# A change to a kernel

A Trainium2 kernel in raw Bass. Each change is traced through the code before it is run; then its result is given, and at the end why.

## The inputs

The reference program's inputs, by name, type and shape:

~~~text
x: float32 [1250, 768]
src: int32 [40000]
dst: int32 [40000]
edge_type_3: int32 [40000]
node_type_3: int32 [1250]
L0_gnn_node_emb: float32 [3, 128]
L0_gnn_w_rel1: float32 [3, 896, 896]
L0_gnn_w_root1: float32 [896, 896]
L0_gnn_b1: float32 [896]
L0_gnn_w_rel2: float32 [3, 896, 768]
L0_gnn_w_root2: float32 [896, 768]
L0_gnn_b2: float32 [768]
L0_gnn_w_rel3: float32 [3, 768, 768]
L0_gnn_w_root3: float32 [768, 768]
L0_gnn_b3: float32 [768]
L0_ffn_router_w: float32 [768, 8]
L0_ffn_wi: float32 [8, 768, 384]
L0_ffn_wo: float32 [8, 384, 768]
L1_gnn_W: float32 [768, 768]
L1_gnn_b: float32 [768]
L1_ffn_norm1_w: float32 [768]
L1_ffn_norm1_b: float32 [768]
L1_ffn_qkv_w: float32 [2304, 768]
L1_ffn_qkv_b: float32 [2304]
L1_ffn_proj_w: float32 [768, 768]
L1_ffn_proj_b: float32 [768]
L1_ffn_norm2_w: float32 [768]
L1_ffn_norm2_b: float32 [768]
L1_ffn_w_gate: float32 [768, 8]
L1_ffn_W1: float32 [8, 768, 384]
L1_ffn_b1: float32 [8, 384]
L1_ffn_W2: float32 [8, 384, 768]
L1_ffn_b2: float32 [8, 768]
~~~

## The kernel

This version passes the check below. Parts that the changes do not touch are left out, as marked.

~~~python
from contextlib import ExitStack
import concourse.bass as bass
from concourse import mybir
F32, F16 = mybir.dt.float32, mybir.dt.float16
I32, U32, U16 = mybir.dt.int32, mybir.dt.uint32, mybir.dt.uint16
ALU = mybir.AluOpType
ACT = mybir.ActivationFunctionType
AX_X = mybir.AxisListType.X
N = 1250
TP = 125
NT = N // TP
D = 768
KD = D // 128
NREL = 3
EP = 125
NBUCKET = NREL * NT
EXPERTS = 8
HID = 384
KH = HID // 128
# ... lines 20 to 24 left out
TYPE_ROWS = 35
NODE_COLS = ((0, 418), (418, 416), (834, 416))
BANKS3 = ((0, 512), (512, 512), (1024, 226))
# ... lines 28 to 33 stand in the diff
PARTS = 16 * len(SPREAD)
HALF = N // 2
# ... lines 36 to 41 left out
def build(nc, a, out):
    E = a["src"].shape[0]
    EJ = E // EP
# ... lines 45 to 47 left out
    with ctx:
        sems = {}
        def sem(name):
            if name not in sems:
                sems[name] = ctx.enter_context(nc.semaphore(name))
            return sems[name]
        def sb(name, shape, dt=F32, scope=ctx):
            return scope.enter_context(nc.sbuf_tensor(name, shape, dt))
        ident = sb("ident", [128, 128])
# ... lines 57 to 61 left out
        rstd = sb("rstd", [128, NT])
# ... lines 63 to 70 stand in the diff
        ones_col = sb("ones_col", [128, 2], F16)
        eye8 = sb("eye8", [128, EXPERTS])
# ... lines 73 to 75 left out
        top_idx_f = sb("top_idx_f", [128, NT, 8])
        logit = sb("logit", [128, NT, EXPERTS])
        row_max = sb("row_max", [128, 2, NT], F16)
        soft = sb("soft", [128, NT, EXPERTS])
        share = sb("share", [128, 4, NT])
# ... lines 81 to 91 left out
        mt = ExitStack()
# ... lines 93 to 100 left out
        chosen16 = sb("chosen16", [128, NT, EXPERTS], F16, mt)
        expert_slot = sb("expert_slot", [128, NT, EXPERTS], F32, mt)
# ... lines 103 to 117 stand in the diff
        mt.close()
        hT_hi = sb("hT_hi", [128, 7, N], F16)
        hT_lo = sb("hT_lo", [128, 7, N], F16)
        hT_hi_flat, hT_lo_flat = (t[:, :, :].rearrange("p k n -> p (k n)") for t in (hT_hi, hT_lo))
        acc = sb("acc", [128, NT, 896])
# ... lines 123 to 129 left out
        onehot.close()
        y = ExitStack()
# ... lines 132 to 138 stand in the diff
        src1 = sb("src1", [128, EJ], F32, edge)
        perm_tile = sb("perm_tile", [128, PERM_RING, ETILES + 1], F16, edge)
# ... lines 141 to 143 left out
        early_rows = [[sb(f"early_{q}{r}", [128, NT, 448], F16, early) for q in ("hi", "lo")] for r in range(NREL - 1)]
# ... lines 145 to 147 left out
        early_rows.append([sb(f"early_{q}2", [128, NT, 448], F16, early) for q in ("hi", "lo")])
# ... lines 149 to 155 left out
        kind = sb("kind", [128, EJ], F32, edge)
# ... lines 157 to 171 left out
        lane_i = sb("lane_i", [128, EJ], I32, edge)
        tile_i = sb("tile_i", [128, EJ], I32, edge)
# ... lines 174 to 180 stand in the diff
        stage = sb("stage", [128, 2, D], F32, e0)
# ... lines 182 to 188 stand in the diff
        packed_rows = sb("packed_rows", [128, 3, 2, D], F16, e1)
# ... lines 190 to 197 stand in the diff
        gcn_stage = sb("gcn_stage", [128, 2, D], F32, e2)
        e2.close()
# ... lines 200 to 222 left out
        ot_hi = sb("ot_hi", [128, N], F16, at)
# ... lines 224 to 235 stand in the diff
            pieces.append((src, k, cols, done, value))
# ... lines 237 to 258 left out
        def w_of(g):
            _, k, cols, _, _ = pieces[g]
# ... lines 261 to 264 left out
        def row(reg3, i, lo, hi, parts=TP):
            return reg3[:parts, bass.ds(i, 1), lo:hi].rearrange("p o n -> p (o n)")
        def cols(t2, start, n, parts=128):
            return t2[:parts, bass.ds(start, n)]
        def spread(eng, dst, src, name):
            for lo, hi in SPREAD:
                eng.dma_start(dst(lo, hi), src(lo, hi)).then_inc(sem(name), 16)
# ... lines 272 to 274 left out
        def node_view(v):
            v = v.rearrange("(t p) d -> p t d", p=TP)
            return lambda lo, hi: v[lo:hi]
# ... lines 278 to 324 left out
        def nth(tag):
            return {"m0": 1, "m1": 2}[tag]
# ... lines 327 to 333 left out
        def _(sp):
# ... lines 335 to 348 left out
            def load_experts(tag, split, region, value):
                w1, w2 = expert_weights[tag]
                for x in range(EXPERTS):
                    if x:
                        sp.wait_ge(sem("w1_split"), 3 * (block_of(tag) + x))
                    else:
                        sp.wait_ge(sem("w_split"), split)
                    sp.dma_start(wraw[:, 0:KD * HID].rearrange("p (k n) -> p k n", k=KD),
                                 w1[x].rearrange("(k p) n -> p k n", p=128)).then_inc(sem("w1_in"), 16)
                    if x == 0:
                        for m in range(NT):
                            sp.wait_ge(sem("pack_low"), NT * nth(tag) - NT + m + 1)
# ... lines 361 to 363 left out
                        sp.wait_ge(sem(region), value)
                    else:
# ... lines 366 to 381 stand in the diff
            load_experts("m1", len(pieces), "pr_free", 4 + 2 * NT * 6)
        @block.gpsimd
        def _(pool):
            pool.iota(pidx[:, 0:1], [[0, 1]], base=0, channel_multiplier=1,
                      allow_small_or_imprecise_dtypes=True).then_inc(sem("iota_ready"), 1)
            pool.iota(iota_n[:, :], [[1, N]], base=0, channel_multiplier=0,
# ... lines 388 to 400 stand in the diff
            def split_to(last):
                while split[0] <= min(last, len(pieces) - 1):
# ... lines 403 to 412 left out
                    pool.tensor_tensor(lo, raw, hi, ALU.subtract).then_inc(sem("w_split"), 1)
# ... lines 414 to 422 left out
            for m in range(NT):
                pool.wait_ge(sem("variance"), 1 + powers("n1") + m)
# ... lines 425 to 437 stand in the diff
                pool.nop().then_inc(sem(f"{tag}_out_free"), 2)
# ... lines 439 to 448 left out
                for t in range(SLOT_TILES[tag]):
                    if t + 2 < TABLE_COLS[tag]:
                        gather(t + 2)
                    if t:
                        pool.wait_ge(sem(f"{tag}_scattered"), 16 * t)
                        pool.nop().then_inc(sem(f"{tag}_out_free"), 1)
# ... lines 455 to 457 left out
                    if tag == "m0":
                        pool.indirect_dma_start(moe_dram[tag][:, :], rows_of_tile, out_ring[:, t % 2, :], None
# ... lines 460 to 466 stand in the diff
            move_rows("m0")
# ... lines 468 to 479 left out
            split_to(proj_pieces[0])
# ... lines 481 to 486 stand in the diff
            act.dma_start(qk_bias[:, :], a["qk_b"]).then_inc(sem("consts_in"), 16)
            act.dma_start(b1_cols[:, :], a["b1x"]).then_inc(sem("consts_in"), 16)
            act.dma_start(router32[:, :, :], a["router"].rearrange("(k p) n -> p k n", p=128)).then_inc(sem("consts_in"), 16)
            act.dma_start(root_raw[:, :], a["root1"][D:896, :]).then_inc(sem("types_in"), 16)
# ... lines 491 to 501 stand in the diff
                    act.wait_ge(sem("t_full"), turned_before(tag) + job + 1)
# ... lines 503 to 505 left out
            def transposed(tag, K, func, pack=None, staged_rows=None, also=lambda m: None):
                for m in range(NT):
                    if pack:
                        act.wait_ge(sem("staged"), staged_before(tag) + m + 1)
                        if m >= 3:
                            act.wait_ge(sem(f"{pack}_rows_out{m % 3}"), PARTS * (m // 3))
# ... lines 512 to 590 left out
            def adjacency(first, last):
                with act.Fori(first, last) as bq:
                    for q in range(4):
                        act.wait_ge(sem("adj_full"), 4 * bq + q + 1)
                        act.activation(row(adj, 2 * bq + q // 2, HALF * (q % 2), HALF * (q % 2 + 1)),
                                       ps[:TP, 2 * q:2 * q + 2, :].rearrange("p a b -> p (a b)")[:, :HALF],
                                       ACT.Copy).then_inc(sem("adj_free"), 1)
            adjacency(0, 9)
# ... lines 599 to 604 stand in the diff
                transposed(f"t{L}", LAYERS[L][0], ACT.Relu)
                relational(L)
            def split_high(tag, x, parts):
                for i in parts:
# ... lines 609 to 613 left out
                    act.activation(hi[:, x % 2, c], raw[:, c], ACT.Copy).then_inc(sem(f"{name}_high"), 1)
            def tokens_high(tag, t):
                act.wait_ge(sem(f"{tag}_turned"), t + 1)
                act.activation(gt_hi[:, :, :].rearrange("p k n -> p (k n)"),
# ... lines 618 to 626 stand in the diff
                    for hc in range(KH):
                        act.wait_ge(sem(f"{tag}_h_full"), KH * t + hc + 1)
                        p = ps[:, 6 + hc % 2, 0:128]
                        if tag == "m0":
                            act.activation(ht_hi[:, hc, :], p, ACT.Relu).then_inc(sem("m0_h_high"), 1)
                        else:
                            b = b1_cols[:, x * KH + hc:x * KH + hc + 1]
                            act.activation(gelu32[:, hc, :], p, ACT.Gelu, bias=b)
                            act.activation(ht_hi[:, hc, :], p, ACT.Gelu, bias=b).then_inc(sem("m1_h_high"), 1)
                        if hc < 2:
                            nxt(hc)
                    tokens_high(tag, t + 1)
                    nxt(2)
                    act.wait_ge(sem(f"{tag}_o_full"), 2 * t + 1)
                    act.wait_ge(sem(f"{tag}_out_free"), t + 1)
                    act.activation(row(out_ring, t % 2, 0, 384, 128), ps[:, 4, 0:384], ACT.Copy,
                                   scale=slot_gate[:, bass.ds(t, 1)]).then_inc(sem(f"{tag}_o_left"), 1)
                    nxt(3, 4, 5)
                for x in range(EXPERTS):
                    lo = act.value_load(expert_start_i[0:1, x:x + 1], min_val=0, max_val=SLOT_TILES[tag])
                    hi = act.value_load(expert_start_i[0:1, x + 1:x + 2], min_val=1, max_val=SLOT_TILES[tag])
                    with act.Fori(lo, lo + 1) as t:
                        if x + 1 < EXPERTS:
                            tile(x, t, lambda *parts: split_high(tag, x + 1, parts))
                        else:
                            tile(x, t)
                    with act.If(lo + 1 < hi):
                        with act.Fori(lo + 1, hi) as t:
                            tile(x, t)
                act.wait_ge(sem(f"{tag}_o_left"), hi + 1)
                act.nop().then_inc(sem(f"{tag}_o_left"), SLOT_TILES[tag])
                act.wait_ge(sem(f"{tag}_scattered"), 16 * SLOT_TILES[tag])
                for h in range(2 if tag == "m0" else 0):
                    spread(act, lambda lo, hi: first_back[lo:hi, 5 * h:5 * h + 5, :],
                           node_view(moe_dram[tag][5 * h * TP:(5 * h + 5) * TP, :]), f"{tag}_back{h}")
# ... lines 662 to 665 left out
            act.activation(soft[:TP, :, :], logit[:TP, :, :], ACT.Exp).then_inc(sem("soft_exp"), 1)
# ... lines 667 to 679 stand in the diff
                act.activation(rows_hi[:TP, m, :], gcn_stage[:TP, m % 2, :], ACT.Copy).then_inc(sem("y_high"), 1)
            spread(act, lambda lo, hi: n1_w[lo:hi, :], all_rows(a["n1_w"]), "affine_in")
# ... lines 682 to 688 left out
            spread(act, lambda lo, hi: bias_b[lo:hi, 0:D], all_rows(a["v_b"]), "bias_in")
# ... lines 690 to 699 stand in the diff
                        m = 2 * i + u
                        act.wait_ge(sem("v_biased"), NT * c + m + 1)
                        act.activation(v_parts[:TP, bass.ds(m, 1), 6 * c:6 * c + 6, 0:HD].rearrange("p o h d -> p (o h) d"),
                                       p32_flat[:TP, 384 * u:384 * (u + 1)].rearrange("p (h d) -> p h d", d=HD),
                                       ACT.Copy).then_inc(sem("v_high"), 1)
            act.wait_ge(sem("v_low"), 2 + 2 * NT)
            spread(act, lambda lo, hi: bias_b[lo:hi, 0:D], all_rows(a["proj_b"]), "bias_in")
            act.nop().then_inc(sem("exp_done"), 5)
# ... lines 708 to 723 left out
            for j in range(HEADS // 2):
# ... lines 725 to 746 left out
                for t, (c0, w) in enumerate(((0, 500), (500, 500), (1000, 250))):
# ... lines 748 to 750 left out
                    act.activation(ot_hi[:, c0:c0 + w], ps[:, 5 + t, 0:w], ACT.Copy).then_inc(sem("ot_high"), 1)
# ... lines 752 to 757 left out
            transposed("n5", KD, ACT.Copy, "m1", stage)
# ... lines 759 to 769 stand in the diff
            act.wait_ge(sem("stored"), 16)
        @block.vector
        def _(dve):
            count = [0]
            def then(ins):
                count[0] += 1
                ins.then_inc(sem("dve_step"), 1)
                dve.wait_ge(sem("dve_step"), count[0])
            def signal(ins, name, value):
                ins.then_inc(sem(name), 1)
                dve.wait_ge(sem(name), value)
            def bcast(col, n):
                return col.to_broadcast([TP, NT, n])
# ... lines 783 to 789 stand in the diff
            dve.tensor_scalar(pick_col[:, :], iota_n[:, :184], 60.0, None, ALU.is_equal)
# ... lines 791 to 795 left out
            dve.wait_ge(sem("edges_in"), 3 * PARTS)
# ... lines 797 to 801 left out
            for b in range(HALVES):
                dve.tensor_scalar(mask[:EP, b, :], bucket[:EP, :], float(b), None, ALU.is_equal).then_inc(sem("masks"), 1)
# ... lines 804 to 835 left out
            def permute(j, k):
                dve.wait_ge(sem("perm_free"), j + 1)
                lane = cols(lane_f, j, 1, EP)
# ... lines 839 to 902 left out
            def types_low(n):
                dve.wait_ge(sem("type_high"), n + 1)
                low = type_part(n)[32:TYPE_ROWS]
# ... lines 906 to 927 left out
            def add_x(c, m):
                i = NT * c + m
                av = acc[:TP, m, 384 * c:384 * (c + 1)]
# ... lines 931 to 934 left out
            def last_rows():
                for i in range(NT + 3):
                    if i < NT:
                        av = acc[:TP, i, 384:D]
# ... lines 939 to 1057 left out
            dve.nop().then_inc(sem("ones_ready"), 1)
# ... lines 1059 to 1062 left out
            then(dve.scalar_tensor_tensor(inv_cnt[:TP, :, :], cnt, 1.0, inv_cnt[:TP, :, :], ALU.min, ALU.mult))
# ... lines 1064 to 1069 stand in the diff
                dve.wait_ge(sem("logits"), NT * nth(tag))
# ... lines 1071 to 1078 left out
            def slots(tag):
                picks = PICKS[tag]
# ... lines 1081 to 1085 left out
                if picks == 1:
                    signal(dve.tensor_copy(chosen16[:TP, :, :], chosen[:TP, 0, :, :]), "chosen", nth(tag))
# ... lines 1088 to 1093 stand in the diff
                then(dve.tensor_scalar(expert_tiles_i[:, :], expert_tiles_i[:, :], 7, None, ALU.arith_shift_right))
# ... lines 1095 to 1100 left out
                then(dve.tensor_scalar(expert_slot0[:, :], expert_start[:, 0:EXPERTS], 128.0, None, ALU.mult))
                for m in range(NT):
# ... lines 1103 to 1108 stand in the diff
                    s, tile, lane = (token_slot_i[:TP, i, c, :] for i in range(3))
# ... lines 1110 to 1126 stand in the diff
                    c = slice(D * (i % 3), D * (i % 3 + 1))
# ... lines 1128 to 1131 left out
            def tokens_low(tag, t):
                dve.wait_ge(sem(f"{tag}_turned"), t + 1)
                dve.tensor_copy(gt_lo[:, :, :].rearrange("p k n -> p (k n)"),
# ... lines 1135 to 1146 stand in the diff
                def tile(t, nxt=lambda *parts: None):
                    for hc in range(KH):
                        dve.wait_ge(sem(f"{tag}_h_high"), KH * t + hc + 1)
# ... lines 1150 to 1177 left out
                dve.nop().then_inc(sem(f"{tag}_o_right"), SLOT_TILES[tag])
            logits_in("m0")
            dve.tensor_tensor(logit[:TP, :, :], logit[:TP, :, :], top_val[:TP, :, 0:1].to_broadcast([TP, NT, EXPERTS]),
                              ALU.subtract).then_inc(sem("soft_in"), 1)
            dve.wait_ge(sem("soft_exp"), 1)
# ... lines 1183 to 1188 stand in the diff
                tiles = range(5 * h, 5 * h + 5)
                dve.wait_ge(sem(f"m0_back{h}"), PARTS)
                av = acc[:TP, 5 * h:5 * h + 5, 0:D]
# ... lines 1192 to 1230 left out
            def gcn_row(m):
                dve.wait_ge(sem("y_full"), 24 * NT + m + 1)
                for c in range(2):
                    av = acc[:TP, m, 384 * c:384 * (c + 1)]
# ... lines 1235 to 1288 left out
            dve.wait_ge(sem("x3_out"), 2 * PARTS)
# ... lines 1290 to 1311 left out
            def projected(j, ms):
                for m in ms:
                    for c in range(2):
                        dve.wait_ge(sem("pr_full"), 2 * NT * j + 2 * m + c + 1)
                        av = acc[:TP, m, 384 * c:384 * (c + 1)]
# ... lines 1317 to 1381 left out
            dve.tensor_tensor(share[:TP, 0, :], top_val[:TP, :, 1:2].rearrange("p m o -> p (m o)"),
                              top_val[:TP, :, 0:1].rearrange("p m o -> p (m o)"), ALU.subtract).then_inc(sem("soft_in"), 1)
            dve.wait_ge(sem("soft_exp"), 2)
# ... lines 1385 to 1409 stand in the diff
            for b in range(HALVES):
# ... lines 1411 to 1617 left out
            def staged(tag, router=None):
                def ready(m):
                    pe.wait_ge(sem("staged"), staged_before(tag) + m + 1)
                if router:
                    pe.wait_ge(sem("router"), nth(router))
                transposed(tag, KD, lambda m, k: stage[:TP, m % 2, 128 * k:128 * (k + 1)], ready, router)
            def ranks(tag):
                pe.wait_ge(sem("chosen"), nth(tag))
# ... lines 1626 to 1629 left out
                              start=False, stop=(d == NT - 1))
# ... lines 1631 to 1636 stand in the diff
                    lhs = row(rows_ring, t % 3, 128 * k, 128 * (k + 1), 128)
# ... lines 1638 to 1640 left out
            def experts(tag):
                turn_tokens(tag, 0)
                for x in range(EXPERTS):
                    w1h, w1l = (w[:, x % 2, 0:KD * HID].rearrange("p (k n) -> p k n", k=KD) for w in (whi, wlo))
                    w2h, w2l = (w[:, x % 2, :].rearrange("p (k n) -> p k n", k=KH) for w in (w2_hi, w2_lo))
                    lo = pe.value_load(expert_start_i[0:1, x:x + 1], min_val=0, max_val=SLOT_TILES[tag])
                    hi = pe.value_load(expert_start_i[0:1, x + 1:x + 2], min_val=1, max_val=SLOT_TILES[tag])
                    pe.wait_ge(sem("w1_split"), 3 * (block_of(tag) + x + 1))
                    pe.wait_ge(sem("w2_split"), 3 * (block_of(tag) + x + 1))
                    with pe.Fori(lo, hi) as t:
                        pe.wait_ge(sem(f"{tag}_tokens_high"), t + 1)
                        pe.wait_ge(sem(f"{tag}_tokens_low"), t + 1)
                        for hc in range(KH):
                            f = slice(128 * hc, 128 * hc + 128)
                            if hc == 2:
                                pe.wait_ge(sem(f"{tag}_h_low"), KH * t + 1)
                            for k in range(KD):
                                p = ps[:, 6 + hc % 2, 0:128]
                                pe.matmul(p, w1h[:, k, f], gt_hi[:, k, :], start=(k == 0), stop=False)
                                pe.matmul(p, w1h[:, k, f], gt_lo[:, k, :], start=False, stop=False)
                                ins = pe.matmul(p, w1l[:, k, f], gt_hi[:, k, :], start=False, stop=(k == KD - 1))
                            ins.then_inc(sem(f"{tag}_h_full"), 1)
                        turn_tokens(tag, t + 1)
                        pe.wait_ge(sem(f"{tag}_h_low"), KH * (t + 1))
# ... lines 1665 to 1674 stand in the diff
                pe.nop().then_inc(sem(f"{tag}_turned"), TABLE_COLS[tag])
            def edge_sums(s):
                if s == 1:
                    pe.wait_ge(sem("soft_in"), 1)
                if s >= 2:
                    pe.wait_ge(sem("adj_sum"), s - 1)
                for q, (t0, n) in enumerate(SUM_COLS):
                    own = t0 <= s < t0 + n
                    p = ps[:TP, SUM_BANKS[s % 2][q], :]
                    for r in range(NREL):
                        ins = pe.matmul(p[:, 0:n * TP], ident16[:TP, :TP], adj[:TP, NT * r + s, t0 * TP:(t0 + n) * TP],
                                        start=(r == 0), stop=(r == NREL - 1 and not own))
                    if own:
                        ins = pe.matmul(p[:, (s - t0) * TP:(s - t0 + 1) * TP], ident16[:TP, :TP], ident16[:TP, :TP],
                                        start=False, stop=True)
# ... lines 1690 to 1699 stand in the diff
                    for q, (c0, w) in enumerate(NODE_COLS):
# ... lines 1701 to 1794 left out
            for j in range(HEADS // 2):
# ... lines 1796 to 1815 left out
                def values(qc, h2):
                    n = 10 * j + 2 * qc + h2
                    pe.wait_ge(sem("p_low"), 2 + 5 * n + 5)
                    for u in range(2):
                        pe.wait_ge(sem("o_free"), 2 * n + u + 1)
                        p = ps[:, 5 + u, 0:HD + 1]
                        for kt in range(NT):
                            ph, pl = p_hi[:TP, h2, kt, u * TP:u * TP + 128], p_lo[:TP, h2, kt, u * TP:u * TP + 128]
                            v = v_parts[:TP, kt, 2 * j + h2, :]
                            pe.matmul(p, ph, v[:, 0:HD + 1], start=(kt == 0), stop=False)
                            pe.matmul(p[:, 0:HD], ph, v[:, HD + 1:129], start=False, stop=False)
                            ins = pe.matmul(p, pl, v[:, 0:HD + 1], start=False, stop=(kt == NT - 1))
                        ins.then_inc(sem("pv_full"), 1)
# ... lines 1829 to 1849 left out
                if more:
# ... lines 1851 to 1870 stand in the diff
# ... lines 1871 to 1903 left out
~~~

## The check

Each version is built for the chip and then run in the instruction-level simulator with its race detector on. The run must end, and the outputs must be finite and agree with the reference within bounds. A version can fail by a data race, a semaphore race, a deadlock, NaN or inf, wrong values, a read of memory that it has not written, or a refusal by the build. The simulator fills memory that was never written with NaN and refuses most reads of bytes that still belong to an earlier tile.

## Change 1, to the kernel above

~~~diff
--- before.py
+++ after.py
@@ -28,6 +28,7 @@
 PICKS = {"m0": 1, "m1": 2}
 SLOT_TILES = {tag: (n * N + 127 * EXPERTS) // 128 for tag, n in PICKS.items()}
 TABLE_COLS = {tag: n + 1 for tag, n in SLOT_TILES.items()}
+EARLY_SUMS = 4
 SUM_COLS = ((0, 4), (4, 3), (7, 3))
 SUM_BANKS = ((4, 5, 6), (7, 0, 1))
 SPREAD = ((0, 112), (112, TP))
@@ -63,8 +64,10 @@
         scaled = sb("scaled", [128, NT])
         two_rstd = sb("two_rstd", [128, NT, 2])
         minus_half = sb("minus_half", [128, NT])
-        gates = sb("gates", [128, NT, EXPERTS])
-        token = sb("token", [128, NT])
+        token1 = sb("token1", [128, NT])
+        token_row = sb("token_row", [128, NT], U32)
+        lanes = sb("lanes", [128, 128], F16)
+        pad_row = sb("pad_row", [128, TABLE_COLS["m1"]])
         ident16 = sb("ident16", [128, 128], F16)
         one_of = sb("one_of", [128, 128], F16)
         before = sb("before", [128, 128], F16)
@@ -103,15 +106,19 @@
         picked_slot = sb("picked_slot", [128, NT, EXPERTS], F32, mt)
         token_slot = sb("token_slot", [128, 2, NT], F32, mt)
         token_slot_i = sb("token_slot_i", [128, 3, 2, NT], I32, mt)
-        token_addr_f = sb("token_addr_f", [128, 2, NT], F32, mt)
-        token_addr = sb("token_addr", [128, 2, NT], U32, mt)
-        records = sb("records", [128, 2, NT, 4], F32, mt)
+        token_lane = sb("token_lane", [128, 2, NT], F16, mt)
+        token_tile = sb("token_tile", [128, 2, NT], F16, mt)
+        share_hi = sb("share_hi", [128, 2, NT], F16, mt)
+        share_lo = sb("share_lo", [128, 2, NT], F32, mt)
+        in_lane = sb("in_lane", [128, 2, NT, 128], F16, mt)
+        in_tile = sb("in_tile", [128, NT, TABLE_COLS["m1"]], F16, mt)
+        tile_values = sb("tile_values", [128, 2, NT, 3, TABLE_COLS["m1"]], F16, mt)
         expert_tiles_f = sb("expert_tiles_f", [128, EXPERTS], F32, mt)
         expert_tiles_i = sb("expert_tiles_i", [128, EXPERTS], I32, mt)
         expert_start = sb("expert_start", [128, EXPERTS + 1], F32, mt)
         expert_start_i = sb("expert_start_i", [128, EXPERTS + 1], I32, mt)
         expert_slot0 = sb("expert_slot0", [128, EXPERTS], F32, mt)
-        table = sb("table", [128, TABLE_COLS["m1"], 4], F32, mt)
+        no_token = sb("no_token", [128, TABLE_COLS["m1"]], F32, mt)
         gather_row = sb("gather_row", [128, TABLE_COLS["m1"]], U32, mt)
         scatter_row = sb("scatter_row", [128, TABLE_COLS["m1"]], U32, mt)
         slot_gate = sb("slot_gate", [128, TABLE_COLS["m1"]], F32, mt)
@@ -132,7 +139,6 @@
         y_hi = sb("y_hi", [128, NT, 448], F16, y)
         y_lo = sb("y_lo", [128, NT, 448], F16, y)
         edge = ExitStack()
-        pad_records = [sb(f"pad_records{i}", [128, cols, 4], F32, edge) for i, cols in enumerate(TABLE_COLS.values())]
         lane_f = sb("lane_f", [128, EJ], F32, edge)
         tile_f = sb("tile_f", [128, EJ], F32, edge)
         dst1 = sb("dst1", [128, EJ], F32, edge)
@@ -174,7 +180,12 @@
         root_raw = sb("root_raw", [128, 896], F32, edge)
         edge.close()
         adj_all = sb("adj", [128, NBUCKET * N + 4], F16, y)
+        b2_parts = sb("b2_parts", [40, D], F16, y)
+        b2_pick = sb("b2_pick", [40, EXPERTS, 128], F16, y)
         adj = adj_all[:, 0:NBUCKET * N].rearrange("p (b n) -> p b n", n=N)
+        b2 = ExitStack()
+        b2_raw = sb("b2_raw", [40, D], F32, b2)
+        b2.close()
         x_half = sb("x_half", [128, 2, 384], F32, y)
         y.close()
         e0 = ExitStack()
@@ -182,7 +193,6 @@
         w2_first = ExitStack()
         w2_raw_first = sb("w2_raw_first", [128, KH * D], F32, w2_first)
         w2_first.close()
-        again = sb("again", [128, 2, D], F32, e0)
         ln_w = sb("ln_w", [128, D], F32, e0)
         ln_b = sb("ln_b", [128, D], F32, e0)
         e1 = ExitStack()
@@ -190,8 +200,6 @@
         w2_raw = sb("w2_raw", [128, KH * D], F32, e1)
         w2_hi = sb("w2_hi", [128, 2, KH * D], F16, e1)
         w2_lo = sb("w2_lo", [128, 2, KH * D], F16, e1)
-        gate_t = sb("gate_t", [EXPERTS, N], F32, e1)
-        b2_rows = sb("b2_rows", [EXPERTS, D], F32, e1)
         e1.close()
         e2 = ExitStack()
         first_back = sb("first_back", [128, NT, D], F32, e2)
@@ -224,12 +232,10 @@
         ot_lo = sb("ot_lo", [128, N], F16, at)
         at.close()
         ps = ctx.enter_context(nc.psum_tensor("ps", [128, 8, 512], F32))
-        x3_dram = nc.dram_tensor("x3_dram", [N, D], F32, kind="Internal").ap()
         early_dram = nc.dram_tensor("early_products", [2 * NREL, 2, TP, NT * 448], F16, kind="Internal").ap()
         rows_dram = nc.dram_tensor("token_rows", [N, 2 * D], F16, kind="Internal").ap()
-        table_dram, moe_dram = {}, {}
+        moe_dram = {}
         for tag, cols_ in TABLE_COLS.items():
-            table_dram[tag] = nc.dram_tensor(f"table_{tag}", [128 * cols_, 4], F32, kind="Internal").ap()
             moe_dram[tag] = nc.dram_tensor(f"moe_{tag}", [N + 128 * cols_, D], F32, kind="Internal").ap()
         pieces = []
         def piece(src, k, cols, done, value):
@@ -366,16 +372,6 @@
                         sp.wait_ge(sem("w2_split"), 3 * (block_of(tag) + x))
                     sp.dma_start(w2_raw_of(tag)[:, :].rearrange("p (k n) -> p k n", k=KH),
                                  w2[x].rearrange("(k p) n -> p k n", p=128)).then_inc(sem("w2_in"), 16)
-                    if x == 0 and tag == "m1":
-                        for m in range(NT):
-                            if m >= 2:
-                                sp.wait_ge(sem("last_sum"), m - 1)
-                            spread(sp, lambda lo, hi: again[lo:hi, m % 2, :],
-                                   lambda lo, hi: x3_dram[m * TP + lo:m * TP + hi, :], f"last_in{m % 2}")
-                        for h in range(2):
-                            sp.wait_ge(sem("gb_free"), NT * (h + 1))
-                            spread(sp, node_view(moe_dram["m1"][5 * h * TP:(5 * h + 5) * TP, :]),
-                                   lambda lo, hi: acc[lo:hi, 5 * h:5 * h + 5, 0:D], "base_out")
             load_pieces(0, first_part)
             load_experts("m0", first_part, "z_full", 18 * NT)
             load_pieces(first_part, len(pieces))
@@ -388,13 +384,12 @@
                       allow_small_or_imprecise_dtypes=True).then_inc(sem("iota_ready"), 1)
             pool.iota(eye8[:, :], [[1, EXPERTS]], base=0, channel_multiplier=0,
                       allow_small_or_imprecise_dtypes=True).then_inc(sem("iota_ready"), 1)
-            pool.iota(token[:, :], [[TP, NT]], base=0, channel_multiplier=1,
+            pool.iota(token1[:, :], [[TP, NT]], base=1, channel_multiplier=1,
                       allow_small_or_imprecise_dtypes=True).then_inc(sem("iota_ready"), 1)
-            for t, (tag, cols_) in zip(pad_records, TABLE_COLS.items()):
-                pool.memset(t[:, :, 0:1], 0.0)
-                pool.memset(t[:, :, 2:4], 0.0)
-                pool.iota(t[:, :, 1:2].rearrange("p a o -> p (a o)"), [[1, cols_]], base=N,
-                          channel_multiplier=cols_, allow_small_or_imprecise_dtypes=True).then_inc(sem("pad_ready"), 1)
+            pool.iota(lanes[:, :], [[1, 128]], base=0, channel_multiplier=0,
+                      allow_small_or_imprecise_dtypes=True).then_inc(sem("iota_ready"), 1)
+            pool.iota(pad_row[:, :], [[128, TABLE_COLS["m1"]]], base=N + 1, channel_multiplier=1,
+                      allow_small_or_imprecise_dtypes=True).then_inc(sem("iota_ready"), 1)
             pool.memset(emb_t[:, :], 0.0).then_inc(sem("pad_ready"), 1)
             pool.memset(minus_half[:, :], -0.5).then_inc(sem("half_ready"), 1)
             split = [FIRST_LATE]
@@ -425,13 +420,6 @@
                 pool.tensor_tensor(rstd[:TP, m:m + 1], rstd[:TP, m:m + 1], minus_half[:TP, 0:1], ALU.pow
                                    ).then_inc(sem("rstd_ready"), 1)
             def move_rows(tag):
-                pool.wait_ge(sem("padded"), 32)
-                pool.wait_ge(sem("records"), nth(tag))
-                for c in range(PICKS[tag]):
-                    for m in range(NT):
-                        pool.indirect_dma_start(table_dram[tag][:, :],
-                                                bass.IndirectOffsetOnAxis(ap=token_addr[:TP, c, m:m + 1], axis=0),
-                                                records[:TP, c, m, :], None).then_inc(sem(f"{tag}_records_out"), 16)
                 pool.wait_ge(sem(f"{tag}_table"), 1)
                 for i, n in enumerate((4, 3, 3)):
                     pool.wait_ge(sem(f"{tag}_rows_out{i}"), PARTS * n)
@@ -460,7 +448,7 @@
                                                 ).then_inc(sem("m0_scattered"), 16)
                     else:
                         if t == 0:
-                            pool.wait_ge(sem("base_out"), 2 * PARTS)
+                            pool.wait_ge(sem("base_out"), 16 * NT)
                         pool.indirect_dma_start(moe_dram[tag][:, :], rows_of_tile, out_ring[:, t % 2, :], None,
                                                 compute_op=ALU.add).then_inc(sem("m1_scattered"), 16)
                 pool.wait_ge(sem(f"{tag}_gathered"), 16 * TABLE_COLS[tag])
@@ -481,6 +469,10 @@
             for j in range(HEADS // 2 - 1):
                 split_to(proj_pieces[j + 1])
             power("n5", rstd)
+            pool.wait_ge(sem("x3_out"), 2 * PARTS)
+            for m in range(NT):
+                pool.indirect_dma_start(moe_dram["m1"][:, :], bass.IndirectOffsetOnAxis(ap=token_row[:TP, m:m + 1], axis=0),
+                                        acc[:TP, m, 0:D], None, compute_op=ALU.add).then_inc(sem("base_out"), 16)
             move_rows("m1")
         @block.scalar
         def _(act):
@@ -491,11 +483,9 @@
             act.dma_start(type_rows, a["node_type"].rearrange("p m -> (p m)").rearrange("(o n) -> o n", o=1
                           ).broadcast_to([TYPE_ROWS, N])).then_inc(sem("types_in"), 16)
             spread(act, lambda lo, hi: bias_b[lo:hi, 0:896], all_rows(a["b1"]), "bias_in")
-            act.wait_ge(sem("pad_ready"), 3)
+            act.wait_ge(sem("pad_ready"), 1)
             for c in (0, 32):
                 act.dma_start(emb_t[:, c:c + 3], a["emb"].rearrange("t d -> d t"), allow_slow_non_contiguous=True).then_inc(sem("types_in"), 16)
-            for t, d in zip(pad_records, table_dram.values()):
-                act.dma_start(d.rearrange("(p t) f -> p t f", p=128), t[:, :, :]).then_inc(sem("padded"), 16)
             def transposed_tile(tag, K, func, m, bank):
                 for q, (k0, k1) in enumerate(((0, 4), (4, K))):
                     job = 2 * m + q
@@ -599,6 +589,8 @@
             act.wait_ge(sem("early_out2"), 2 * EARLY_STORES)
             adjacency(9, NBUCKET // 2)
             relational(0)
+            for c in (0, 32):
+                act.dma_start(b2_raw[c:c + EXPERTS, :], a["b2x"]).then_inc(sem("b2_in"), 16)
             for L in (1, 2):
                 act.wait_ge(sem("y_free"), 2 + 8 * NT * L)
                 spread(act, lambda lo, hi: bias_b[lo:hi, 0:D], all_rows(a[f"b{L + 1}"]), "bias_in")
@@ -618,9 +610,6 @@
                                ps[:, 0:2, :].rearrange("p a b -> p (a b)")[:, 0:D], ACT.Copy
                                ).then_inc(sem(f"{tag}_tokens_high"), 1)
             def experts(tag):
-                act.wait_ge(sem(f"{tag}_records_out"), 16 * NT * PICKS[tag])
-                act.dma_start(table[:, 0:TABLE_COLS[tag], :], table_dram[tag].rearrange("(p t) f -> p t f", p=128)
-                              ).then_inc(sem(f"{tag}_table_in"), 16)
                 tokens_high(tag, 0)
                 act.wait_ge(sem(f"{tag}_table"), 1)
                 def tile(x, t, nxt=lambda *parts: None):
@@ -667,13 +656,17 @@
             for i, n in enumerate((4, 3, 3)):
                 act.wait_ge(sem(f"m0_rows_out{i}"), PARTS * n)
             split_high("m0", 0, range(3))
-            for s in range(NT):
+            def edge_sums(s):
                 act.wait_ge(sem("edge_sums"), s + 1)
                 for q, (t0, n) in enumerate(SUM_COLS):
                     ins = act.activation(adj[:TP, 2 * NT + s, t0 * TP:(t0 + n) * TP], ps[:TP, SUM_BANKS[s % 2][q], 0:n * TP], ACT.Copy)
                 ins.then_inc(sem("adj_sum"), 1)
+            for s in range(EARLY_SUMS):
+                edge_sums(s)
             split_high("m0", 0, range(3, 6))
             experts("m0")
+            for s in range(EARLY_SUMS, NT):
+                edge_sums(s)
             spread(act, lambda lo, hi: bias_b[lo:hi, 0:D], all_rows(a["gcn_b"]), "bias_in")
             for m in range(NT):
                 act.wait_ge(sem("staged"), staged_before("n2") + m + 1)
@@ -690,10 +683,10 @@
             for m in range(NT):
                 if m == 6:
                     act.wait_ge(sem("gcn_added"), 2 * 5)
-                    spread(act, node_view(x3_dram[0:5 * TP, :]), lambda lo, hi: acc[lo:hi, 0:5, 0:D], "x3_out")
+                    spread(act, node_view(moe_dram["m1"][0:5 * TP, :]), lambda lo, hi: acc[lo:hi, 0:5, 0:D], "x3_out")
                 transposed_tile("n4", KD, ACT.Copy, m, 2)
             act.wait_ge(sem("gcn_added"), 2 * NT)
-            spread(act, node_view(x3_dram[5 * TP:, :]), lambda lo, hi: acc[lo:hi, 5:NT, 0:D], "x3_out")
+            spread(act, node_view(moe_dram["m1"][5 * TP:N, :]), lambda lo, hi: acc[lo:hi, 5:NT, 0:D], "x3_out")
             for c in range(2):
                 with act.Fori(0, NT // 2) as i:
                     for u in range(2):
@@ -759,11 +752,6 @@
             act.wait_ge(sem("soft_in"), 2)
             act.activation(share[:TP, 1, :], share[:TP, 0, :], ACT.Exp).then_inc(sem("soft_exp"), 1)
             split_high("m1", 0, range(6))
-            act.dma_start(b2_rows[:, :], a["b2x"]).then_inc(sem("b2_in"), 16)
-            for q in range(3):
-                act.wait_ge(sem("gt_full"), q + 1)
-                w = 500 if q < 2 else 250
-                act.activation(gate_t[:, 500 * q:500 * q + w], ps[0:EXPERTS, 4 + q, 0:w], ACT.Copy).then_inc(sem("gt_done"), 1)
             experts("m1")
             whole = lambda t: t.rearrange("n d -> (n d)").rearrange("(p f) -> p f", f=3000)
             act.dma_start(whole(out), whole(moe_dram["m1"][0:N, :])).then_inc(sem("stored"), 16)
@@ -783,7 +771,7 @@
             dve.memset(zeros[:, :], 0.0)
             dve.memset(slot[:EP, :, :], 0.0)
             dve.memset(cum[:, 0:1], 0.0)
-            dve.wait_ge(sem("iota_ready"), 4)
+            dve.wait_ge(sem("iota_ready"), 6)
             then(dve.tensor_scalar(ident[:, :], iota_n[:, :128], pidx[:, 0:1], None, ALU.is_equal))
             dve.memset(one_of[:, :], 1.0)
             dve.tensor_scalar(ident16[:, :], iota_n[:, :128], pidx[:, 0:1], None, ALU.is_equal)
@@ -1064,6 +1052,18 @@
             then(dve.tensor_reduce(dinv[:TP, :], cnt, AX_X, ALU.add))
             dve.tensor_scalar(dinv[:TP, :], dinv[:TP, :], 1.0, None, ALU.add).then_inc(sem("variance"), 1)
             relational(0)
+            dve.tensor_scalar(token_row[:TP, :], token1[:TP, :], -1.0, None, ALU.add)
+            then(dve.memset(b2_parts[:, :], 0.0))
+            then(dve.memset(b2_pick[:, :, :], 0.0))
+            dve.wait_ge(sem("b2_in"), 32)
+            for c in (0, 32):
+                p = slice(c, c + EXPERTS)
+                dve.tensor_copy(b2_pick[p, :, :], ident[p, p].rearrange("p (x o) -> p x o", o=1
+                                                                         ).to_broadcast([EXPERTS, EXPERTS, 128]))
+                ins = dve.tensor_copy(b2_parts[p, :], b2_raw[p, :])
+            then(ins)
+            p = slice(32, 32 + EXPERTS)
+            dve.tensor_tensor(b2_parts[p, :], b2_raw[p, :], b2_parts[p, :], ALU.subtract).then_inc(sem("b2_split"), 1)
             for L in (1, 2):
                 relational(L)
             def logits_in(tag):
@@ -1088,6 +1088,13 @@
                 else:
                     signal(dve.tensor_tensor(chosen16[:TP, :, :], chosen[:TP, 0, :, :], chosen[:TP, 1, :, :], ALU.add),
                            "chosen", nth(tag))
+                for c in range(picks):
+                    ins = dve.tensor_copy(share_hi[:TP, c, :], share[:TP, 0 if tag == "m0" else 2 + c, :])
+                then(ins)
+                for c in range(picks):
+                    ins = dve.tensor_tensor(share_lo[:TP, c, :], share[:TP, 0 if tag == "m0" else 2 + c, :],
+                                            share_hi[:TP, c, :], ALU.subtract)
+                then(ins)
                 dve.wait_ge(sem("ranked"), nth(tag))
                 then(dve.tensor_scalar(expert_tiles_f[:, :], ps[:, 3, 0:EXPERTS], 127.0, None, ALU.add))
                 then(dve.tensor_copy(expert_tiles_i[:, :], expert_tiles_f[:, :]))
@@ -1103,6 +1110,9 @@
                     ins = dve.tensor_tensor(expert_slot[:TP, m, :], ps[:TP, 2, m * EXPERTS:(m + 1) * EXPERTS],
                                             expert_slot0[:TP, :], ALU.add)
                 then(ins)
+                cols_ = TABLE_COLS[tag]
+                wide = lambda t, w: t.rearrange("p (m o) -> p m o", o=1).to_broadcast([TP, NT, w])
+                rows = lambda t, w: t.rearrange("p (o n) -> p o n", o=1).to_broadcast([TP, NT, w])
                 for c in range(picks):
                     then(dve.tensor_tensor(picked_slot[:TP, :, :], chosen[:TP, c, :, :], expert_slot[:TP, :, :], ALU.mult))
                     then(dve.tensor_reduce(token_slot[:TP, c, :], picked_slot[:TP, :, :], AX_X, ALU.add))
@@ -1110,17 +1120,25 @@
                     then(dve.tensor_copy(s, token_slot[:TP, c, :]))
                     dve.tensor_scalar(tile, s, 7, None, ALU.arith_shift_right)
                     then(dve.tensor_scalar(lane, s, 127, None, ALU.bitwise_and))
-                    then(dve.tensor_copy(token_addr_f[:TP, c, :], lane))
-                    then(dve.scalar_tensor_tensor(token_addr_f[:TP, c, :], token_addr_f[:TP, c, :], float(TABLE_COLS[tag]),
-                                                  tile, ALU.mult, ALU.add))
-                    dve.tensor_copy(token_addr[:TP, c, :], token_addr_f[:TP, c, :])
-                    col = lambda f: records[:TP, c, :, f:f + 1].rearrange("p m o -> p (m o)")
-                    dve.tensor_copy(col(0), token[:TP, :])
-                    dve.tensor_copy(col(1), token[:TP, :])
-                    dve.tensor_copy(col(2), share[:TP, 0 if tag == "m0" else 2 + c, :])
-                    ins = dve.memset(records[:TP, c, :, 3:4], 0.0)
-                then(ins)
-                dve.nop().then_inc(sem("records"), 1)
+                    dve.tensor_copy(token_tile[:TP, c, :], tile)
+                    then(dve.tensor_copy(token_lane[:TP, c, :], lane))
+                    then(dve.tensor_tensor(in_tile[:TP, :, 0:cols_], rows(lanes[:TP, 0:cols_], cols_),
+                                           wide(token_tile[:TP, c, :], cols_), ALU.is_equal))
+                    for f, v in enumerate((token1[:TP, :], share[:TP, 0 if tag == "m0" else 2 + c, :], share_lo[:TP, c, :])):
+                        dve.tensor_tensor(tile_values[:TP, c, :, f, 0:cols_], in_tile[:TP, :, 0:cols_], wide(v, cols_), ALU.mult)
+                    signal(dve.tensor_tensor(in_lane[:TP, c, :, :], rows(lanes[:TP, :], 128),
+                                             wide(token_lane[:TP, c, :], 128), ALU.is_equal),
+                           "placed", PICKS["m0"] * (nth(tag) - 1) + c + 1)
+            def slot_rows(tag):
+                cols_ = TABLE_COLS[tag]
+                found, gate, low = (ps[:, 3, 32 * f:32 * f + cols_] for f in range(3))
+                dve.wait_ge(sem("tabled"), nth(tag))
+                dve.tensor_scalar(gather_row[:, 0:cols_], found, -1.0, 0.0, ALU.add, ALU.max)
+                dve.tensor_copy(slot_gate[:, 0:cols_], gate)
+                then(dve.scalar_tensor_tensor(no_token[:, 0:cols_], found, 0.0, pad_row[:, 0:cols_], ALU.is_equal, ALU.mult))
+                dve.tensor_tensor(slot_gate[:, 0:cols_], slot_gate[:, 0:cols_], low, ALU.add)
+                then(dve.scalar_tensor_tensor(scatter_row[:, 0:cols_], found, -1.0, no_token[:, 0:cols_], ALU.add, ALU.add))
+                dve.nop().then_inc(sem(f"{tag}_table"), 1)
             def split_low(tag, x, parts):
                 for i in parts:
                     name = ("w1", "w2")[i // 3]
@@ -1135,12 +1153,6 @@
                                 ps[:, 2:4, :].rearrange("p a b -> p (a b)")[:, 0:D]
                                 ).then_inc(sem(f"{tag}_tokens_low"), 1)
             def experts(tag):
-                dve.wait_ge(sem(f"{tag}_table_in"), 16)
-                col = lambda f: table[:, 0:TABLE_COLS[tag], f:f + 1].rearrange("p t o -> p (t o)")
-                for t, f in ((gather_row, 0), (scatter_row, 1), (slot_gate, 2)):
-                    ins = dve.tensor_copy(t[:, 0:TABLE_COLS[tag]], col(f))
-                then(ins)
-                dve.nop().then_inc(sem(f"{tag}_table"), 1)
                 dve.nop().then_inc(sem(f"{tag}_o_left"), 1)
                 dve.nop().then_inc(sem(f"{tag}_o_right"), 1)
                 tokens_low(tag, 0)
@@ -1183,6 +1195,7 @@
             then(dve.tensor_reduce(share[:TP, 0, :], soft[:TP, :, :], AX_X, ALU.add))
             then(dve.reciprocal(share[:TP, 0, :], share[:TP, 0, :]))
             slots("m0")
+            slot_rows("m0")
             split_low("m0", 0, range(6))
             experts("m0")
             def half_rows(h):
@@ -1385,25 +1398,9 @@
             then(dve.tensor_scalar(share[:TP, 2, :], share[:TP, 1, :], 1.0, None, ALU.add))
             then(dve.reciprocal(share[:TP, 2, :], share[:TP, 2, :]))
             then(dve.tensor_tensor(share[:TP, 3, :], share[:TP, 1, :], share[:TP, 2, :], ALU.mult))
-            for m in range(NT):
-                dve.tensor_scalar(gates[:TP, m, :], eye8[:TP, :], top_idx_f[:TP, m, 0:1], share[:TP, 2, m:m + 1],
-                                  ALU.is_equal, ALU.mult)
-                ins = dve.tensor_scalar(soft[:TP, m, :], eye8[:TP, :], top_idx_f[:TP, m, 1:2], share[:TP, 3, m:m + 1],
-                                        ALU.is_equal, ALU.mult)
-            then(ins)
-            signal(dve.tensor_tensor(gates[:TP, :, :], gates[:TP, :, :], soft[:TP, :, :], ALU.add), "gates_ready", 1)
             slots("m1")
+            slot_rows("m1")
             split_low("m1", 0, range(6))
-            for m in range(NT):
-                dve.wait_ge(sem(f"last_in{m % 2}"), PARTS * (m // 2 + 1))
-                dve.tensor_tensor(acc[:TP, m, 0:D], acc[:TP, m, 0:D], again[:TP, m % 2, :], ALU.add
-                                  ).then_inc(sem("last_sum"), 1)
-            for m in range(NT):
-                dve.wait_ge(sem("last_sum"), m + 1)
-                for c in range(2):
-                    dve.wait_ge(sem("gb_full"), 2 * m + c + 1)
-                    av = acc[:TP, m, 384 * c:384 * (c + 1)]
-                    dve.tensor_tensor(av, ps[:TP, c + 4 * (m % 2), 0:384], av, ALU.add).then_inc(sem("gb_free"), 1)
             experts("m1")
         @block.tensor
         def _(pe):
@@ -1631,6 +1628,15 @@
                 for m in range(NT):
                     ins = pe.matmul(ps[:, 3, 0:EXPERTS], one_of[:TP, :], chosen16[:TP, m, :], start=(m == 0), stop=(m == NT - 1))
                 ins.then_inc(sem("ranked"), 1)
+            def table(tag):
+                cols_ = TABLE_COLS[tag]
+                for c in range(PICKS[tag]):
+                    pe.wait_ge(sem("placed"), PICKS["m0"] * (nth(tag) - 1) + c + 1)
+                    for m in range(NT):
+                        ins = pe.matmul(ps[:, 3, 0:96].rearrange("p (f t) -> p f t", f=3)[:, :, 0:cols_],
+                                        in_lane[:TP, c, m, :], tile_values[:TP, c, m, :, 0:cols_],
+                                        start=(c == 0 and m == 0), stop=(c == PICKS[tag] - 1 and m == NT - 1))
+                ins.then_inc(sem("tabled"), 1)
             def turn_tokens(tag, t):
                 pe.wait_ge(sem(f"{tag}_gathered"), 16 * (t + 1))
                 for k in range(2 * KD):
@@ -1665,10 +1671,13 @@
                         pe.wait_ge(sem(f"{tag}_o_left"), t + 1)
                         pe.wait_ge(sem(f"{tag}_o_right"), t + 1)
                         for c in range(2):
+                            if tag == "m1":
+                                pe.matmul(ps[:, 4 + c, 0:384], b2_pick[:, x, :], b2_parts[:, 384 * c:384 * (c + 1)],
+                                          start=True, stop=False)
                             for k in range(KH):
                                 ins = three(ps[:, 4 + c, 0:384], (ht_hi[:, k, :], ht_lo[:, k, :]),
                                             (w2h[:, k, 384 * c:384 * (c + 1)], w2l[:, k, 384 * c:384 * (c + 1)]),
-                                            k == 0, k == KH - 1)
+                                            tag == "m0" and k == 0, k == KH - 1)
                             ins.then_inc(sem(f"{tag}_o_full"), 1)
                 pe.wait_ge(sem(f"{tag}_tokens_high"), hi + 1)
                 pe.wait_ge(sem(f"{tag}_tokens_low"), hi + 1)
@@ -1690,10 +1699,16 @@
                 ins.then_inc(sem("edge_sums"), 1)
             edge_sums(0)
             ranks("m0")
-            for s in range(1, NT):
+            for s in range(1, EARLY_SUMS):
+                edge_sums(s)
+            table("m0")
+            pe.wait_ge(sem("adj_sum"), EARLY_SUMS)
+            experts("m0")
+            pe.wait_ge(sem("m0_o_left"), SLOT_TILES["m0"] + 2)
+            pe.wait_ge(sem("m0_o_right"), SLOT_TILES["m0"] + 2)
+            for s in range(EARLY_SUMS, NT):
                 edge_sums(s)
             pe.wait_ge(sem("adj_sum"), NT)
-            experts("m0")
             def source_sums(k, s):
                 pe.wait_ge(sem("y_free"), 2 + 24 * NT + s + 1)
                 for x in (rows_hi, rows_lo):
@@ -1851,20 +1866,8 @@
                     rows_maxima(j + 1)
             staged("n5", "m1")
             ranks("m1")
-            pe.wait_ge(sem("gates_ready"), 1)
-            for q in range(3):
-                for m in range(4 * q, min(4 * q + 4, NT)):
-                    ins = pe.transpose(ps[0:EXPERTS, 4 + q, (m % 4) * TP:(m % 4 + 1) * TP], gates[:TP, m, :], ident[:TP, :TP])
-                ins.then_inc(sem("gt_full"), 1)
-            pe.wait_ge(sem("gt_done"), 3)
-            pe.wait_ge(sem("b2_in"), 16)
-            for m in range(NT):
-                for c in range(2):
-                    if m >= 2:
-                        pe.wait_ge(sem("gb_free"), 2 * (m - 2) + c + 1)
-                    pe.matmul(ps[:TP, c + 4 * (m % 2), 0:384], gate_t[:, m * TP:(m + 1) * TP], b2_rows[:, 384 * c:384 * (c + 1)],
-                              start=True, stop=True).then_inc(sem("gb_full"), 1)
-            pe.wait_ge(sem("gb_free"), 2 * NT)
+            table("m1")
+            pe.wait_ge(sem("b2_split"), 1)
             experts("m1")
 def kernel(**x):
     import numpy as np
~~~

### Trace

1. The diff, in order.
   - `EARLY_SUMS = 4` is new.
   - `gates` and `token` give way to `token1`, `token_row`, `lanes` and `pad_row`. Records and `table` give way to `in_lane`, `in_tile`, `tile_values`, `share_hi/lo` and `no_token`.
   - `pad_records`, `again`, `gate_t`, `b2_rows`, `x3_dram` and `table_dram` are dropped.
   - `b2_parts`, `b2_pick` and `b2_raw` are placed behind `adj_all`.
   - SP loses the base/again traffic. Pool gets iotas of `lanes` and `pad_row` and an accumulating `base_out`.
   - ACT runs edge sums 0..3 before `experts("m0")` and 4..9 after it, and loads `b2_raw`.
   - DVE builds one-hots and `slot_rows`. PE gains `table` in bank 3, a bias matmul in banks 4/5, and the split edge sums.

2. Iotas. `iota_ready` has pidx, iota_n, eye8 and token1, plus lanes and pad_row: 6, and DVE waits for 6. `pad_ready` now has only the emb_t memset: 1, and ACT waits for 1. Both counts agree.

3. Table arithmetic. SLOT_TILES are 2266//128 = 17 and 3516//128 = 27, so TABLE_COLS are 18 and 28. Each field gets 32 columns of bank 3, and 28 fits. `token1` goes up to 1250, which fp16 holds exactly (integers up to 2048). An empty slot has found = 0, so the scatter row is -1 + (1251 + p + 128t) = 1250 + p + 128t. At p=127, t=27 that is 4833, and `moe_dram` has 1250 + 3584 = 4834 rows. In bounds. The gather row becomes max(-1, 0) = 0, a valid row. The gate is hi plus lo, near fp32.

4. Does `table` overwrite bank 3 while DVE reads counts there? `placed` is signalled after the `then(...)` that read `ps[:, 3, 0:EXPERTS]`. For m1 the first value is 1·(2-1)+0+1 = 2 and the last 3; the increments are one from m0 and two from m1. Closed. In `slot_rows` each VectorE op has a single PSUM tensor input, as the Trainium skill's PSUM page requires ("at most one tensor input from PSUM"). `start` is set only at c=0, m=0, for all three fields together, so no group clears another's bits.

5. Bias matmul for m1: `start=True` on `b2_pick`/`b2_parts` with 40 partitions, then `three(..., False, ...)`. Partitions 8..31 are zero from the memsets, and 0..7 and 32..39 are filled behind `b2_in` 32. `b2_split` is waited. Closed. Whether `x_half`, which shares bytes with `b2_raw`, is idle by then depends on lines left out.

6. `base_out`: ten DMAs of 16 = 160, awaited by `16 * NT`. Rows of different m are distinct, and `x3_out` 2·PARTS orders them behind the plain store. Closed.

7. Split edge sums, PSUM. PE waits `adj_sum` 4 before `experts("m0")`. Afterwards it waits `m0_o_left` 19: one nop, hi tiles, and 17 more give hi + 18, while without the 17 the value is at most 18. Banks 4..7 are free by then and banks 0, 1 by the token waits. The PSUM side holds for o_left; the DVE lines for o_right are partly left out.

8. Do the SBUF bytes still allow late sums? Offsets per partition from the start of scope `y`:
   - y_hi and y_lo: 2·8960, giving 0..17920.
   - `adj` starts at 17920, 2500 bytes per bucket. Buckets 4..9: 27920..42920. Buckets 14..19: 52920..67920. Buckets 20..29 lie from 67920.
   - `y.close()` precedes e0, so e0 overlays this. `stage` 0..6144; `w2_raw_first` is closed; with `again` removed, ln_w and ln_b end at 12288.
   - e1: packed_rows 12288..21504, w2_raw 21504..30720, w2_hi 30720..39936, w2_lo 39936..49152.
   - e2 starts at 12288 as well: `first_back` 10·768·4 = 30720 bytes, 12288..43008.

   In the old layout first_back was 18432..49152, with all sums finished before experts, so only buckets from 67920 on were live. That order is what the change breaks.

9. Late sums: `edge_sums(4)` reads buckets 4, 14, 24; s=9 reads 9, 19, 29. Meanwhile `experts("m0")` on PE reads w2_hi and w2_lo for both tags, so they have been written. w2_hi 30720..39936 covers parts of buckets 5..8, and w2_lo reaches 8..12. These writes precede the late sums through `w2_split`, so they are ordered, but buckets 5..9 hold weights when sums 5..9 read them. The GCN adjacency is then wrong.

10. `first_back`: at the end of ACT `experts("m0")` the order is the nop on `m0_o_left`, then the wait for `m0_scattered`, then the two `spread` DMAs into `first_back`. PE is released by that nop and by `m0_o_right`, neither of which waits for the DMAs. For h=1, tiles 5..9 lie at 27648..43008, which covers all of buckets 4..9. PE reads `adj[:TP, s, ...]` for s = 4..9 there. Does anything order them? `edge_sums(s)` waits only `adj_sum` s-1: 3 for s=4, 4 for s=5, met before the experts. For s=6 it waits 5, which ACT gives after issuing the DMAs, but issue is not completion. The only printed reader-side wait is DVE's `m0_back{h}`, and PE never waits on it. So the DMA write and the PE reads of buckets 4..9 are unordered. For h=0, 12288..27648 touches buckets 0..3 only, already summed.

11. Ranking. The unordered DMA write against PE reads exists in any schedule and is what a race detector reports during the run. The clobbering in step 9 would show only as wrong values at the end. The forecast is therefore a data race on the `adj` bytes shared with `first_back`, with wrong values as the runner-up.

Verdict before the run: it fails with a data race (chance of passing: 6 in 100).

### Result

The version read memory that it had not written, or went out of bounds.

~~~text
RuntimeError: Attempt to read data for sbuf tensor adj (id: 122) accessed memory that's potentially conflicting with
  - w2_hi (line 56, 
~~~

## Trying a fix

Step 9 found it: the message's `adj` read meets `w2_hi`, 30720..39936, over buckets 5..8 of sums 5..8; the text is cut there. `EARLY_SUMS = 4` defers them. Finishing all ten first also removes step 10's `first_back` overlap, which moving the weights alone would leave.

~~~diff
--- before.py
+++ after.py
@@ -29,5 +29,5 @@
 SLOT_TILES = {tag: (n * N + 127 * EXPERTS) // 128 for tag, n in PICKS.items()}
 TABLE_COLS = {tag: n + 1 for tag, n in SLOT_TILES.items()}
-EARLY_SUMS = 4
+EARLY_SUMS = NT
 SUM_COLS = ((0, 4), (4, 3), (7, 3))
 SUM_BANKS = ((4, 5, 6), (7, 0, 1))
~~~

PE and ACT share the constant, so both run ten sums first, and `adj_sum` reaches 10 before `experts("m0")`; results in buckets 20..29 start at 67920, above the weights and `first_back`. The matmul table and the bias in `experts("m1")` stay. The run has not yet reached the later phases: left-out attention tensors may overlay `b2_parts` and `b2_pick` at 92928..96512, and the removal of `again` shifts others. That leaves a substantial risk. Chance of passing: 62 in 100.

The patched version passed the check.

The run confirms that finishing every sum before `experts("m0")` removes the refused read, and that the later phases pass; it was not run on a chip. The patch cures the fault in program order. It gives up the split around the experts, though the matmul table and folded bias remain. The late loops are now empty, so PE's waits on `m0_o_left` and `m0_o_right` before them no longer protect a sum and could go too.

## Why change 1 failed

The rule is the check's own: most reads are refused on bytes that another tile has taken, and the overlap comes from the scopes in the code. `e1` reuses the bytes of `adj` once `y` is closed. Before the change these tiles overlapped as well. Only order protected them: ACT copied out all sums before `split_high("m0", 0, range(3, 6))`, and PE waited for `adj_sum` NT before its experts. By the code, a chip would be harmed too: the late sums would add expert weights as if they were adjacency. That is not run.

The trace in hindsight. Step 9 reached the real fault, with correct byte ranges. Step 11 ranked it second by saying that the clobbering "would show only as wrong values at the end". The simulator also tests which tile holds the bytes that are read, so that test had to be applied to step 9's own overlap. Step 9 itself had the weight writes ordered before the late reads, so waiting on a schedule was not needed for a refusal.

Step 11 also ranked the `first_back` DMA first. Step 10 shows only that the DMA and the reads are unordered. At s = 5 PE needs `adj_sum` 4, met before the experts, so the refusal can come before any DMA write lands.

The race in step 10 follows from the printed waits, but no run reported it. The patched version does not have it: PE waits for `adj_sum` NT before `experts("m0")`, and ACT issues the DMAs into `first_back` only after those experts have scattered. The counts in step 7 and the layout in step 8 hold on recount.

To carry over. When reads of a buffer are moved past a phase whose tiles overlay it, list the byte ranges of those tiles. This check refuses most late reads of bytes that such a tile has taken, even where the overwrite is ordered, before the outputs are compared.
